# A change to a kernel

A Trainium2 kernel in raw Bass. Each change is traced through the code before it is run; then its result is given, and at the end why.

## The inputs

From the reference program:

~~~python
kernel_name = 'mk_xattn_seq_d2_seqx_r4_1b2e32'
~~~

The reference program's inputs, by name, type and shape:

~~~text
x: float32 [16, 128, 512]
ctx_2048: float32 [16, 128, 512]
mask_BxS2_ik0: int32 [16, 128]
mask_Bx1xSxS2_ff0: float32 [16, 1, 128, 128]
L0_xattn_q_w: float32 [512, 512]
L0_xattn_q_b: float32 [512]
L0_xattn_kv_w: float32 [512, 1024]
L0_xattn_kv_b: float32 [1024]
L0_xattn_out_w: float32 [512, 512]
L0_xattn_out_b: float32 [512]
L0_xattn_postnorm_w: float32 [512]
L0_xattn_mlp_w1: float32 [512, 2048]
L0_xattn_mlp_b1: float32 [2048]
L0_xattn_mlp_w2: float32 [2048, 512]
L0_xattn_mlp_b2: float32 [512]
L1_xattn_Wq: float32 [512, 512]
L1_xattn_bq: float32 [512]
L1_xattn_Wk: float32 [512, 128]
L1_xattn_bk: float32 [128]
L1_xattn_Wv: float32 [512, 128]
L1_xattn_bv: float32 [128]
L1_xattn_Wo: float32 [512, 512]
L1_xattn_bo: float32 [512]
L1_xattn_gamma: float32 [512]
L1_xattn_beta: float32 [512]
~~~

## The kernel

This version passes the check below. Parts that the changes do not touch are left out, as marked.

~~~python
from contextlib import ExitStack
import concourse.bass as bass
from concourse import mybir
F32 = mybir.dt.float32
F32R = mybir.dt.float32r
I32 = mybir.dt.int32
ALU = mybir.AluOpType
ACT = mybir.ActivationFunctionType
AX = mybir.AxisListType
B, R, H = 16, 128, 512
P = 128
KC = H // P
# ... lines 13 to 18 left out
NEWTON = 3
# ... lines 20 to 26 left out
class Walk:
    def __init__(self, per_step):
        self.per_step, self.n, self.it, self.steps = per_step, dict.fromkeys(per_step, 0), None, 0
    def enter(self, it, steps):
        self.it, self.steps, self.entered = it, steps, dict(self.n)
    def leave(self, iterations):
# ... lines 33 to 36 left out
        self.it = None
    def so_far(self, name, slots=1, slot=0):
        before = (self.n[name] - slot + slots - 1) // slots
        if self.it is not None:
            assert self.per_step[name] * self.steps % slots == 0
            before = before + self.it * (self.per_step[name] * self.steps // slots)
# ... lines 43 to 45 left out
        before = self.so_far(name, slots, slot)
# ... lines 47 to 52 left out
class Staging:
# ... lines 54 to 74 left out
    def load(self, sp, u):
        before = self.sharing(u)[:-1]
        if before:
            sp.wait_ge(self.split, self.splits(before[-1] + 1))
        for parts, cols, frm in self.units[u][1]:
            to = self.view(u)[parts]
            sp.dma_start(to if cols is None else to[:, :, cols], frm).then_inc(self.loaded[self.slot(u)], 16)
# ... lines 82 to 87 left out
    def take_lo(self, nc, dve, u, targets):
        for n, (view, (hi, lo)) in enumerate(targets):
            dve.wait_ge(self.hi, self.splits(u) + n + 1)
            nc.vector.tensor_tensor(lo, view(self.view(u)), hi.bitcast(F32), ALU.subtract)\
# ... lines 92 to 94 left out
def split_product(nc, out, stationary, moving, chunks, first=True, last=True):
    for k in range(chunks):
        for a, b in PASSES:
            mm = nc.tensor.matmul(out, stationary(a, k), moving(b, k),
                                  start=first and k == 0 and (a, b) == PASSES[0],
                                  stop=last and k == chunks - 1 and (a, b) == PASSES[-1])
    return mm
def xattn_kernel(nc, x, ctx_rows, key_mask, add_mask, q_w0, q_b0, kv_w0, kv_b0, out_w0, out_b0, post_w0,
                 w1, b1, w2, b2, Wq, bq, Wk, bk, Wv, bv, Wo, bo, gamma, beta, out):
    with ExitStack() as top:
        ident = top.enter_context(nc.sbuf_tensor("ident", [P, P], F32))
        kept_n = nc.dram_tensor("kept_n", [B, P, KC, R], F32, kind="Internal").ap()
        kept_y = nc.dram_tensor("kept_y", [B, R, H], F32, kind="Internal").ap()
        kept_c = nc.dram_tensor("kept_c", [B, 2, P, KC, R], F32, kind="Internal").ap()
# ... lines 109 to 116 left out
        J = [top.enter_context(nc.psum_tensor(f"J{j}", [P, 512], F32)) for j in range(2)]
# ... lines 118 to 139 left out
        ahead = [top.enter_context(nc.sbuf_tensor(f"{name}_1", [P, width], F32))
                 for name, width in (("bq_all", H), ("bo_all", H), ("nw_all", H), ("nb_all", H),
# ... lines 142 to 152 left out
        def load_ahead(sp):
# ... lines 154 to 158 left out
            for s in range(2):
                sp.dma_start(ahead[5 + s][:, :], add_mask[s, 0]).then_inc(loaded[f"mask_loaded{s}"], 16)
                sp.wait_ge(sems["c_stored"][s], 32 * (B // 2))
# ... lines 162 to 171 left out
def attention(nc, top, staging, L, ident, handed, banks, x, ctx_rows, mask, q_b, kv_b, o_b,
              norm_w, norm_b, out):
    S, J, O, T = banks
# ... lines 175 to 178 left out
    def sem(name):
        return top.enter_context(nc.semaphore(f"{name}_{L}"))
# ... lines 181 to 185 left out
    with st:
# ... lines 187 to 195 left out
        nw_all = sb("nw_all", [P, H])
# ... lines 197 to 201 left out
        else:
            nb_all = sb("nb_all", [P, H])
# ... lines 204 to 212 left out
        if L == 0:
            KT = [[sb(f"KT{i}{h}", [P, KC, keys], F32R) for h in HALVES] for i in range(2)]
            V = [sb(f"V{i}", [P, 2, H]) for i in range(2)]
# ... lines 216 to 218 left out
        else:
            Cn = sb("Cn", [P, KW1])
            KT = [[sb(f"KT{i}{h}", [P, 2, R], F32R) for h in HALVES] for i in range(2)]
            V = [sb(f"V{i}", [P, SB, 2, 32]) for i in range(2)]
# ... lines 223 to 229 left out
        res = sb("res", [P, H])
        nrm = sb("nrm", [P, H])
        stat = sb("stat", [P, 16])
        if L == 1:
            three_halves = sb("three_halves", [P, 1])
            fin = [sb(f"fin{i}", [P, H]) for i in range(2)]
        consts_loaded, zeroed, prepared = map(sem, ("consts_loaded", "zeroed", "prepared"))
        if L == 0:
            staging.views = [t[:, 2 * u:2 * u + 2, :].rearrange("p j n -> p (j n)")
                             for t in pr + [pT] for u in range(2)]
            rows_loaded = [sem(f"rows_loaded{i}") for i in range(2)]
        else:
            rows_loaded = sems["y_loaded"]
            c_loaded = [sem(f"c_loaded{i}") for i in range(2)]
            parity_ready, c_hi = sem("parity_ready"), sem("c_hi")
        mask_loaded = [sem(f"mask_loaded{i}") for i in range(2)]
        stored = [sem(f"stored{i}") for i in range(2)]
        J_full = [sem(f"J_full{i}") for i in range(2)]
        J_taken = [sem(f"J_taken{i}") for i in range(2)]
        S_full = [sem(f"S_full{i}") for i in range(SB)]
        S_taken = [sem(f"S_taken{i}") for i in range(SB)]
        O_full, O_taken, T_full, T_taken = map(sem, ("O_full", "O_taken", "T_full", "T_taken"))
        (resid_ready, madd_ready, hT_hi, bank_seen, p_ready, rec_ready, normed,
         aT_hi, q_hi, k_hi, summed, squared, small, guess_ready, newton, root_ready, nrm_ready, scaled, fin_ready) = map(
            sem, ("resid_ready", "madd_ready", "hT_hi", "bank_seen", "p_ready", "rec_ready", "normed",
                  "aT_hi", "q_hi", "k_hi", "summed", "squared", "small", "guess_ready", "newton",
                  "root_ready", "nrm_ready", "scaled", "fin_ready"))
        PER_STEP = dict(J=10 if L == 0 else 5, S=2 * ROUNDS, O=ROUNDS, T=2 - L, entry=1, hT=len(KINDS),
                        pair=2 * ROUNDS, bank=SB * ROUNDS, q=1, k=KC, aT=ROUNDS, done=1, normed=1,
                        newton=4 * NEWTON, c=1, cin=1, cT=1,
                        small=1 + 1 + 2 * NEWTON if L == 0 else 3 + 1)
# ... lines 261 to 433 left out
        def all_entries(eng, w, do):
# ... lines 435 to 439 left out
            with eng.Fori(0, (B - 4) // 2) as it:
                w.enter(it, 2)
                entry(do, it * 2 + 2, 0)
                entry(do, it * 2 + 3, 1)
                w.leave((B - 4) // 2)
            do["handover"]()
            entry(do, B - 2, 0, turned=False)
            entry(do, B - 1, 1, ahead=False, turned=False)
            if L == 1:
                do["norm"](B - 2, 0)
                do["affine"](B - 2, 0)
            do["probs"](B - 1, 1, 1)
            do["values"](B - 1, 1, 1)
            do["output"](B - 1, 1)
            if L == 1:
                do["moments"](B - 1, 1)
                do["root"](B - 1, 1)
            do["norm"](B - 1, 1)
            do["affine"](B - 1, 1)
            do["finish"](B - 1, 1)
            do["store"](B - 1, 1)
        with nc.Block() as block:
            @block.sync
            def _(sp):
# ... lines 464 to 522 left out
                if L == 0:
# ... lines 524 to 528 left out
                    vectors([(bq_all[:, :], q_b), (bo_all[:, :], o_b), (nw_all[:, :], norm_w),
# ... lines 530 to 539 left out
                else:
                    for s in range(2):
                        sp.wait_ge(sems["y_stored"][s], 16 * (B // 2))
                        sp.wait_ge(sems["c_stored"][s], 32 * (B // 2))
                        sp.nop().then_inc(stored[s], 16)
                    load_context(0, 0)
                    load_mask(0, 0)
                    vectors([(bq_all[:, :], q_b), (bo_all[:, :], o_b), (nw_all[:, :], norm_w), (nb_all[:, :], norm_b),
# ... lines 548 to 553 left out
                    def store_out(b, s):
                        sp.wait_ge(fin_ready, b + 1)
                        sp.dma_start(out[b], fin[s][:, :]).then_inc(stored[s], 16)
                    load(0, 0)
                    load(1, 1)
                    with sp.Fori(0, (B - 4) // 2) as it:
                        for s in range(2):
                            load(it * 2 + s + 2, s)
                            store_out(it * 2 + s, s)
                    for b in range(B - 4, B):
                        store_out(b, b % 2)
                    for s in range(2):
                        sp.wait_ge(stored[s], 16 * (B // 2 + 1))
            @block.gpsimd
            def _(pool):
# ... lines 569 to 583 left out
                if L == 1:
                    pool.nop().then_inc(scaled, 1)
                def normalise(b, s, r, pair):
                    slot = r % 2
                    pool.wait_ge(rec_ready, w.event("pair"))
                    for j in (2 * pair, 2 * pair + 1):
                        part = pr[slot][:, j, :].rearrange("p (h k) -> p h k", k=keys)
                        by = rec[slot][:, j * per_bank:(j + 1) * per_bank]
                        pool.tensor_tensor(part, part, by.unsqueeze(2).broadcast_to([P, per_bank, keys]),
                                           ALU.mult).then_inc(normed, 1)
                def residual(b, s):
# ... lines 595 to 598 left out
                    pool.tensor_tensor(resid[s][:, :], natural_rows[s][1], bo_all[:, :], ALU.add)\
                        .then_inc(resid_ready, 1)
                def root(b, s):
                    y, t, h = (stat[:, c:c + 1] for c in (2, 3, 10))
                    pool.wait_ge(guess_ready, b + 1)
                    for _ in range(NEWTON):
                        for to, in0, in1, op in ((t, y, y, ALU.mult), (t, t, h, ALU.mult),
                                                 (t, t, three_halves[:, :], ALU.add), (y, y, t, ALU.mult)):
# ... lines 607 to 609 left out
                def affine(b, s):
                    if L == 1:
                        _, n = w.use("done", 2)
                        pool.wait_ge(nrm_ready, b + 1)
                        pool.wait_ge(stored[s], (n + 1) * 16)
                        pool.tensor_tensor(fin[s][:, :], nrm[:, :], nw_all[:, :], ALU.mult).then_inc(scaled, 1)
                        pool.wait_ge(scaled, b + 2)
                        pool.tensor_tensor(fin[s][:, :], fin[s][:, :], nb_all[:, :], ALU.add)\
                            .then_inc(fin_ready, 1)
                all_entries(pool, w, engine_ops(normalise=normalise, residual=residual, root=root, affine=affine))
            @block.scalar
            def _(act):
# ... lines 622 to 653 left out
                def turn_context(b, s):
# ... lines 655 to 658 left out
                    for a in range(2):
                        last = nc.scalar.activation(KT[s][0][:, a, :], J[j][:, 0:R], ACT.Copy,
                                                    scale=parity[:, a:a + 1])
                    last.then_inc(c_hi, 1)
# ... lines 663 to 665 left out
                def exp(b, s, r, j):
# ... lines 667 to 670 left out
                    for h in range(per_bank):
                        part = pr[slot][:, j, h * keys:(h + 1) * keys]
                        at = slice(j * per_bank + h, j * per_bank + h + 1)
                        last = nc.scalar.activation(part, part, ACT.Exp, bias=nmax[slot][:, at], scale=-1.0,
                                                    accum_out=den[slot][:, at])
                    last.then_inc(p_ready, 1)
# ... lines 677 to 681 left out
                def output(b, s):
                    j, n = w.use("J", 2)
                    if L == 0:
                        act.wait_ge(J_taken[j], n + 1)
                        nc.scalar.activation(nrm[:, :], res[:, :], ACT.Square, accum_out=stat[:, 0:1])\
# ... lines 687 to 700 left out
            def _(dve):
                w = Walk(PER_STEP)
                if L == 1:
                    halves = ident[:, :].rearrange("p (m a d) -> p a m d", a=2, d=DH1)
                    for a in range(2):
                        last = nc.vector.tensor_reduce(parity[:, a:a + 1], halves[:, a], AX.XY, ALU.add)
                        last.then_inc(parity_ready, 1)
# ... lines 708 to 713 left out
                def turn_low(b, s, kind):
                    if L == 0 and kind == 0:
                        _, n = w.use("entry", 2)
                        dve.wait_ge(mask_loaded[s], (n + 1) * 16)
                        nc.vector.tensor_scalar(madd[s][:, 0:R], mrow[s][:, :], 0.0, NEG, ALU.is_equal,
                                                ALU.mult).then_inc(madd_ready, 1)
# ... lines 720 to 722 left out
                    nc.vector.tensor_tensor(hT[1][:, :, of_kind[kind], :],
                                            J[j][:, :].rearrange("p (k r) -> p k r", k=KC),
                                            hT[0][:, :, of_kind[kind], :].bitcast(F32), ALU.subtract)\
                        .then_inc(J_taken[j], 1)
                def query(b, s):
# ... lines 728 to 732 left out
                    if L == 0:
                        nc.vector.tensor_tensor(Qn[:, :], J[j][:, :], bq_all[:, :], ALU.add)\
                            .then_inc(J_taken[j], 1)
                    else:
                        def by_group(t):
                            return t[:, :].rearrange("p (g c d) -> p g c d", c=GROUPS1, d=DH1)
                        nc.vector.tensor_tensor(Qn[:, :].rearrange("p (c g d) -> p g c d", c=GROUPS1, d=DH1),
                                                by_group(J[j]), by_group(bq_all), ALU.add)\
                            .then_inc(J_taken[j], 1)
                def key(b, s, c):
# ... lines 743 to 745 left out
                    nc.vector.scalar_tensor_tensor(KT[s][1][:, c, :], J[j][:, 0:keys], bk_part[:, c, 0:1],
                                                   KT[s][0][:, c, :].bitcast(F32), ALU.add, ALU.subtract)\
                        .then_inc(J_taken[j], 1)
                def context(b, s):
                    j, n = w.use("J", 2)
                    dve.wait_ge(J_full[j], n + 1)
                    nc.vector.tensor_tensor(Cn[:, :], J[j][:, 0:KW1], bc_all[:, 0:KW1], ALU.add)
                    for a in range(2):
                        def heads(t):
                            return t[:, KW1:2 * KW1].rearrange("p (m a d) -> p a m d", a=2, d=DH1)[:, a]
                        last = nc.vector.tensor_tensor(V[s][:, :, a, a * DH1:(a + 1) * DH1],
                                                       heads(J[j]), heads(bc_all), ALU.add)
                    last.then_inc(J_taken[j], 1)
                def value(b, s, kind):
                    j, n = w.use("J", 2)
                    dve.wait_ge(J_full[j], n + 1)
                    nc.vector.tensor_tensor(V[s][:, kind, :], J[j][:, :],
                                            bkv_all[:, :].rearrange("p (f two) -> p f two", two=2)[:, :, 1],
                                            ALU.add).then_inc(J_taken[j], 1)
                def turn_query(b, s):
# ... lines 766 to 768 left out
                    nc.vector.scalar_tensor_tensor(QT[s][1][:, :, :], T[:, :].rearrange("p (k r) -> p k r", k=KC),
                                                   scale, QT[s][0][:, :, :].bitcast(F32), ALU.mult, ALU.subtract)\
                        .then_inc(T_taken, 1)
                def turn_context(b, s):
# ... lines 773 to 775 left out
                    for a in range(2):
                        last = nc.vector.scalar_tensor_tensor(
                            KT[s][1][:, a, :], J[j][:, 0:R], parity[:, a:a + 1],
                            KT[s][0][:, a, :].bitcast(F32), ALU.mult, ALU.subtract)
                    last.then_inc(J_taken[j], 1)
# ... lines 781 to 783 left out
                def mask(b, s, r, pair):
# ... lines 785 to 792 left out
                    for j in (2 * pair, 2 * pair + 1):
                        dve.wait_ge(S_full[j], n + 1)
                        dve.nop().then_inc(bank_seen, 1)
                        for h in range(per_bank):
                            cols = slice(h * keys, (h + 1) * keys)
                            last = nc.vector.tensor_tensor_reduce(
                                pr[slot][:, j, cols], S[j][:, cols], madd[s][:, :], -1.0, FAR, ALU.add,
                                ALU.min, nmax[slot][:, j * per_bank + h:j * per_bank + h + 1])
                        last.then_inc(S_taken[j], 1)
                def normalise(b, s, r, pair):
                    slot = r % 2
                    sums = slice(pair * 2 * per_bank, (pair + 1) * 2 * per_bank)
                    for j in range(2):
                        last = w.event("bank")
                    dve.wait_ge(p_ready, last)
# ... lines 808 to 813 left out
                def values(b, s, r):
# ... lines 815 to 820 left out
                    nc.vector.tensor_tensor(lo, result, hi.bitcast(F32), ALU.subtract).then_inc(O_taken, 1)
                added = []
                def output(b, s):
# ... lines 824 to 827 left out
                    nc.vector.tensor_tensor(res[:, :], J[j][:, :], resid[s][:, :], ALU.add)\
                        .then_inc(J_taken[j], 1)
                def guess():
                    m, y, t, h = (stat[:, c:c + 1] for c in (1, 2, 3, 10))
                    nc.vector.tensor_scalar(h, m, -0.5, None, ALU.mult)
# ... lines 833 to 835 left out
                    nc.vector.tensor_scalar(y.bitcast(I32), t.bitcast(I32), -1.0, float(0x5F3759DF), ALU.mult,
                                            ALU.add).then_inc(guess_ready, 1)
                def newton_steps():
                    y, t, h = (stat[:, c:c + 1] for c in (2, 3, 10))
                    for _ in range(NEWTON):
                        nc.vector.scalar_tensor_tensor(t, y, h, y, ALU.mult, ALU.mult).then_inc(small, 1)
                        dve.wait_ge(small, w.event("small"))
                        nc.vector.scalar_tensor_tensor(y, t, 1.5, y, ALU.add, ALU.mult).then_inc(small, 1)
                        dve.wait_ge(small, w.event("small"))
                def moments(b, s):
                    if L == 1:
                        dve.wait_ge(*added[0])
                        nc.vector.bn_stats(stat[:, 4:10], res[:, :]).then_inc(summed, 1)
                        dve.wait_ge(summed, b + 1)
                        mean_e, var_e, mean_o, var_o, gap, var = (
                            stat[:, c:c + 1] for c in (5, 6, 8, 9, 11, 12))
                        nc.vector.tensor_tensor(stat[:, 0:1], mean_e, mean_o, ALU.add)
                        nc.vector.scalar_tensor_tensor(var, var_e, H * EPS, var_o, ALU.add, ALU.add)
                        nc.vector.tensor_tensor(gap, mean_e, mean_o, ALU.subtract).then_inc(small, 1)
                        dve.wait_ge(small, w.event("small"))
                        nc.vector.tensor_scalar(stat[:, 0:1], stat[:, 0:1], 0.5, None, ALU.mult)
                        nc.vector.scalar_tensor_tensor(stat[:, 13:14], gap, 0.25, gap, ALU.mult, ALU.mult)\
                            .then_inc(small, 1)
                        dve.wait_ge(small, w.event("small"))
                        nc.vector.scalar_tensor_tensor(stat[:, 1:2], var, 1.0 / H, stat[:, 13:14], ALU.mult,
                                                       ALU.add).then_inc(small, 1)
                        dve.wait_ge(small, w.event("small"))
                        guess()
                def norm(b, s):
                    done = w.event("normed")
                    if L == 0:
                        dve.wait_ge(squared, done)
                        nc.vector.tensor_scalar(stat[:, 1:2], stat[:, 0:1], 1.0 / H, EPS, ALU.mult, ALU.add)\
# ... lines 869 to 871 left out
                        dve.wait_ge(guess_ready, done)
                        newton_steps()
                        nc.vector.scalar_tensor_tensor(nrm[:, :], res[:, :], stat[:, 2:3], nw_all[:, :],
                                                       ALU.mult, ALU.mult).then_inc(nrm_ready, 1)
                    else:
                        dve.wait_ge(root_ready, done)
                        dve.wait_ge(scaled, done)
                        nc.vector.tensor_scalar(nrm[:, :], res[:, :], stat[:, 0:1], stat[:, 2:3],
                                                ALU.subtract, ALU.mult).then_inc(nrm_ready, 1)
# ... lines 881 to 889 left out
            def _(pe):
# ... lines 891 to 979 left out
                    pe.wait_ge(O_taken, n)
                    for j in range(SB):
                        pe.wait_ge(S_taken[j], turned[r] + 1)
                    if L == 0:
                        for c in range(RC):
                            for kind in range(2):
                                for j in range(SB):
                                    head = 4 * (RC * r + c) + j
                                    at = (c * 2 + kind) * R
                                    mm = nc.tensor.matmul(O[32 * j:32 * (j + 1), c * R:(c + 1) * R],
                                                          V[s][:, kind, head * DH0:(head + 1) * DH0],
                                                          pT[:, j, at:at + R], start=kind == 0, stop=kind == 1)
                    else:
                        for a in range(2):
                            for j in range(SB):
                                mm = nc.tensor.matmul(O[32 * j:32 * (j + 1), 0:RC * R], V[s][:, j, a, :],
                                                      pT[:, j, a * RC * R:(a + 1) * RC * R],
                                                      start=a == 0, stop=a == 1)
                    mm.then_inc(O_full, 1)
                def output(b, s):
                    pe.wait_ge(O_taken, w.event("done") * ROUNDS)
                    j, n = w.use("J", 2)
                    pe.wait_ge(J_taken[j], n)
                    split_product(nc, J[j][:, :], lambda h, k: aT[s if L else 0][h][:, k, :], lambda h, k: wo[h][:, k, :], KC)\
                        .then_inc(J_full[j], 1)
                def finish(b, s):
                    if L == 0:
                        _, n = w.use("T")
                        pe.wait_ge(T_taken, n)
                        pe.wait_ge(nrm_ready, w.so_far("done"))
                        for k in range(KC):
                            mm = nc.tensor.transpose(T[:, k * R:(k + 1) * R], nrm[:, k * P:(k + 1) * P], ident[:, :])
                        mm.then_inc(T_full, 1)
                all_entries(pe, w, engine_ops(weights_ready=weights_ready, turn=turn, query=query, key=key, value=value,
                                              turn_query=turn_query, context=context, turn_context=turn_context,
                                              scores=scores, probs=probs, values=values, output=output,
                                              finish=finish, projected=projected))
class Entry:
    def __init__(self, n, it=None):
# ... lines 1019 to 1024 stand in the diff
        fixed = self.n * per + more
        return fixed if self.it is None else self.it * (2 * per) + fixed
    def uses(self, per):
        fixed = (self.n // 2 + 1) * per
        return fixed if self.it is None else self.it * per + fixed
    def index(self):
        return self.n if self.it is None else self.it * 2 + self.n
def wait(eng, sem, value):
    if not isinstance(value, int) or value > 0:
        eng.wait_ge(sem, value)
def at(b, ahead, operation, *which):
    e = b.plus(ahead)
    if e.exists():
        operation(e, *which)
def all_periods(eng, period):
    for n in range(-2, 4):
        period(Entry(n))
    with eng.Fori(0, (B - 6) // 2) as it:
        period(Entry(4, it))
        period(Entry(5, it))
    for n in range(B - 2, B + 2):
        period(Entry(n))
def second_attention(nc, top, staging, ident, handed, banks, mask, weights, ahead, cT0, loaded, out):
    S, G, O, T = banks
    PT = (O, T)
    (_, kept_y, kept_c), _, y_rows, sems = handed
    STEPS, EIGHT = ROUNDS * SB, 2 * SB
    scale = float(DH1) ** -0.5
    KW1 = KV1 * DH1
    st = ExitStack()
    def sb(name, shape, dt=F32):
        return st.enter_context(nc.sbuf_tensor(f"{name}_1", shape, dt))
    def sem(name):
        return top.enter_context(nc.semaphore(f"{name}_1"))
    with st:
        wq, wo, wc = weights
        bq_all, bo_all, nw_all, nb_all, bc_all = ahead[:5]
        madd = ahead[5:]
        parity = sb("parity", [P, 2])
        three_halves = sb("three_halves", [P, 1])
        cT = [cT0, [sb(f"cT1{h}", [P, KC, R], F32R) for h in HALVES]]
        resid = [sb(f"resid{i}", [P, H]) for i in range(2)]
        hT = [sb(f"hT{h}", [P, KC, R], F32R) for h in HALVES]
        Qn = sb("Qn", [P, H])
        QT = [[sb(f"QT{i}{h}", [P, KC, R], F32R) for h in HALVES] for i in range(2)]
        Cn = sb("Cn", [P, KW1])
        KT = [[sb(f"KT{i}{h}", [P, 2, R], F32R) for h in HALVES] for i in range(2)]
        V = [sb(f"V{i}", [P, SB, 2, 32]) for i in range(2)]
        pr = [sb(f"pr{k}", [P, 2 * RC, R]) for k in range(STEPS)]
        nmax = [sb(f"nmax{k}", [P, 2 * RC]) for k in range(STEPS)]
        den = [sb(f"den{r}", [P, RC * EIGHT]) for r in range(ROUNDS)]
        rec = [sb(f"rec{r}", [P, RC * EIGHT]) for r in range(ROUNDS)]
        wide = [sb(f"wide{r}", [P, RC * EIGHT, DH1]) for r in range(ROUNDS)]
        pT = [sb(f"pT{r}", [P, SB, RC, 2, R]) for r in range(ROUNDS)]
        an = [sb(f"an{r}", [P, RC * R]) for r in range(ROUNDS)]
        inv = [sb(f"inv{r}", [P, RC * R]) for r in range(ROUNDS)]
        aT = [[sb(f"aT{i}{h}", [P, KC, R], F32R) for h in HALVES] for i in range(2)]
        res, nrm = sb("res", [P, H]), sb("nrm", [P, H])
        stat = sb("stat", [P, 16])
        fin = [sb(f"fin{i}", [P, H]) for i in range(2)]
        y_loaded = sems["y_loaded"]
        consts_loaded = loaded["consts_loaded"]
        mask_loaded, c_loaded = ([loaded[f"{n}{i}"] for i in range(2)] for n in ("mask_loaded", "c_loaded"))
        prepared, parity_ready = map(sem, ("prepared", "parity_ready"))
        stored = [sem(f"stored{i}") for i in range(2)]
        turned, q_full, qt_full, c_full, ct_full, s_full, o_full, out_full = map(
            sem, ("turned", "q_full", "qt_full", "c_full", "ct_full", "s_full", "o_full", "out_full"))
# ... lines 1092 to 1098 stand in the diff
        summed, small, guess_ready, nrm_ready = map(sem, ("summed", "small", "guess_ready", "nrm_ready"))
        a_hi, a_ready, resid_ready, newton, root_ready, scaled, fin_ready = map(
            sem, ("a_hi", "a_ready", "resid_ready", "newton", "root_ready", "scaled", "fin_ready"))
        SMALL = 3
        HOME = dict(turn=1, query=1, turn_query=1, context=0, turn_context=0, inverse0=1, inverse1=0, values0=0,
                    values1=0, output=1)
        ORDER = (("inverse1", -1), ("turn_query", 1), ("values1", -1), ("turn", 2), ("context", 1), ("output", -1),
                 ("turn_context", 1), ("inverse0", 0), ("values0", 0), ("query", 2))
        EMPTIED = dict(turn=(h_ready, 1, 1), query=(q_added, 1, 1), turn_query=(q_ready, 1, 1), context=(c_ready, 1, 1),
                       turn_context=(k_ready, 1, 1), inverse0=(r_spread, 2, 1), inverse1=(r_spread, 2, 2),
                       values0=(a_scaled, 2, 1), values1=(a_scaled, 2, 2), output=(res_ready, 1, 1))
        def bank(use):
            return G[HOME[use]]
        with nc.Block() as block:
            @block.sync
            def _(sp):
                def load_context(e):
                    wait(sp, c_full, e.count(1, -1))
                    for h in range(2):
                        sp.dma_start(cT[e.s][h][:, :, :].bitcast(F32), kept_c[e.index(), h])\
                            .then_inc(c_loaded[e.s], 16)
                def load_mask(e):
                    wait(sp, masked, e.count(STEPS, -STEPS))
                    sp.dma_start(madd[e.s][:, :], mask[e.index(), 0]).then_inc(mask_loaded[e.s], 16)
                def load_rows(e):
                    sp.wait_ge(resid_ready, e.count(1, -1))
# ... lines 1125 to 1131 stand in the diff
                def period(b):
                    if not first_two(b.plus(2)):
                        at(b, 2, load_context)
                    if not first_two(b.plus(2)):
                        at(b, 2, load_rows)
                    if not first_two(b.plus(2)):
                        at(b, 2, load_mask)
                    at(b, -2, store)
                for s in range(2):
                    sp.wait_ge(sems["y_stored"][s], 16 * (B // 2))
                    sp.nop().then_inc(stored[s], 16)
                load_context(Entry(1))
                all_periods(sp, period)
                for s in range(2):
                    sp.wait_ge(stored[s], 16 * (B // 2 + 1))
            @block.gpsimd
            def _(pool):
                for s in range(2):
                    pool.memset(V[s][:, :, :, :], 0.0).then_inc(prepared, 1)
                pool.memset(three_halves[:, :], 1.5).then_inc(prepared, 1)
                pool.wait_ge(prepared, 3)
                pool.wait_ge(consts_loaded, 96)
                pool.nop().then_inc(scaled, 1)
                def residual(e):
                    wait(pool, res_ready, e.count(1, -1))
                    pool.wait_ge(y_loaded[e.s], e.uses(16))
                    pool.tensor_tensor(resid[e.s][:, :], y_rows[e.s][:, :], bo_all[:, :], ALU.add)\
                        .then_inc(resid_ready, 1)
                def attended(e, r):
                    if r == 0:
                        wait(pool, out_full, e.count(1, -1))
                    hi, lo = (t[:, RC * r:RC * (r + 1), :].rearrange("p c r -> p (c r)") for t in aT[e.s])
                    pool.wait_ge(a_scaled, e.count(ROUNDS, r + 1))
                    pool.nop().then_inc(a_seen, 1)
                    pool.tensor_copy(hi, an[r][:, :]).then_inc(a_hi, 1)
                    pool.wait_ge(a_hi, e.count(ROUNDS, r + 1))
                    pool.tensor_tensor(lo, an[r][:, :], hi.bitcast(F32), ALU.subtract).then_inc(a_ready, 1)
                def widen(e, r):
                    pool.wait_ge(rec_ready, e.count(ROUNDS, r + 1))
                    wait(pool, r_full, e.count(ROUNDS, r - 1))
                    pool.nop().then_inc(rec_seen, 1)
# ... lines 1173 to 1178 stand in the diff
                    for _ in range(NEWTON):
                        for to, in0, in1, op in ((t, y, y, ALU.mult), (t, t, h, ALU.mult),
                                                 (t, t, three_halves[:, :], ALU.add), (y, y, t, ALU.mult)):
                            step += 1
                            pool.tensor_tensor(to, in0, in1, op).then_inc(newton, 1)
# ... lines 1184 to 1189 stand in the diff
                    pool.wait_ge(scaled, e.count(1, 2))
                    pool.tensor_tensor(fin[e.s][:, :], fin[e.s][:, :], nb_all[:, :], ALU.add).then_inc(fin_ready, 1)
                def period(b):
                    at(b, -1, attended, 0)
                    at(b, -1, widen, 1)
                    at(b, -2, root)
                    at(b, -1, attended, 1)
                    at(b, -2, affine)
                    at(b, 0, widen, 0)
                    at(b, 1, residual)
                all_periods(pool, period)
            @block.scalar
            def _(act):
                def turn(e):
                    act.wait_ge(turned, e.count(1, 1))
                    nc.scalar.activation(hT[0][:, :, :], bank("turn")[:, :].rearrange("p (k r) -> p k r", k=KC), ACT.Copy)\
                        .then_inc(h_hi, 1)
                def turn_query(e):
                    act.wait_ge(qt_full, e.count(1, 1))
                    nc.scalar.activation(QT[e.s][0][:, :, :], bank("turn_query")[:, :].rearrange("p (k r) -> p k r", k=KC),
                                         ACT.Copy, scale=scale).then_inc(q_hi, 1)
                def turn_context(e):
                    act.wait_ge(ct_full, e.count(1, 1))
                    for a in range(2):
                        last = nc.scalar.activation(KT[e.s][0][:, a, :], bank("turn_context")[:, 0:R], ACT.Copy,
                                                    scale=parity[:, a:a + 1])
                    last.then_inc(k_hi, 1)
                def exp(e, k):
                    r, j = k // SB, k % SB
                    act.wait_ge(masked, e.count(STEPS, k + 1))
                    if j == 0:
                        wait(act, rec_ready, e.count(ROUNDS, r - 1))
                    for i in range(2 * RC):
                        at = (i // 2) * EIGHT + 2 * j + i % 2
                        last = nc.scalar.activation(pr[k][:, i, :], pr[k][:, i, :], ACT.Exp, bias=nmax[k][:, i:i + 1],
                                                    scale=-1.0, accum_out=den[r][:, at:at + 1])
                    last.then_inc(exped, 1)
                def copy(e, k):
                    r, j = k // SB, k % SB
                    act.wait_ge(p_full[k % 2], e.count(SB, k // 2 + 1))
# ... lines 1230 to 1256 left out
            def _(dve):
                halves = ident[:, :].rearrange("p (m a d) -> p a m d", a=2, d=DH1)
                for a in range(2):
                    nc.vector.tensor_reduce(parity[:, a:a + 1], halves[:, a], AX.XY, ALU.add).then_inc(parity_ready, 1)
                def turn(e):
                    dve.wait_ge(h_hi, e.count(1, 1))
                    nc.vector.tensor_tensor(hT[1][:, :, :], bank("turn")[:, :].rearrange("p (k r) -> p k r", k=KC),
                                            hT[0][:, :, :].bitcast(F32), ALU.subtract).then_inc(h_ready, 1)
                def query(e):
# ... lines 1266 to 1268 left out
                    nc.vector.tensor_tensor(Qn[:, :].rearrange("p (c g d) -> p g c d", c=GROUPS1, d=DH1),
                                            by_group(bank("query")), by_group(bq_all), ALU.add).then_inc(q_added, 1)
                def turn_query(e):
                    dve.wait_ge(q_hi, e.count(1, 1))
                    nc.vector.scalar_tensor_tensor(QT[e.s][1][:, :, :], bank("turn_query")[:, :].rearrange("p (k r) -> p k r", k=KC),
                                                   scale, QT[e.s][0][:, :, :].bitcast(F32), ALU.mult, ALU.subtract)\
                        .then_inc(q_ready, 1)
                def context(e):
# ... lines 1277 to 1279 left out
                    nc.vector.tensor_tensor(Cn[:, :], bank("context")[:, 0:KW1], bc_all[:, 0:KW1], ALU.add)
                    for a in range(2):
                        last = nc.vector.tensor_tensor(V[e.s][:, :, a, a * DH1:(a + 1) * DH1],
                                                       heads(bank("context"), a), heads(bc_all, a), ALU.add)
                    last.then_inc(c_ready, 1)
                def turn_context(e):
                    dve.wait_ge(k_hi, e.count(1, 1))
                    for a in range(2):
                        last = nc.vector.scalar_tensor_tensor(
                            KT[e.s][1][:, a, :], bank("turn_context")[:, 0:R], parity[:, a:a + 1],
                            KT[e.s][0][:, a, :].bitcast(F32), ALU.mult, ALU.subtract)
                    last.then_inc(k_ready, 1)
                def mask_max(e, k):
                    j = k % SB
                    if k == 0:
                        dve.wait_ge(mask_loaded[e.s], e.uses(16))
# ... lines 1296 to 1298 left out
                    dve.nop().then_inc(scores_seen, 1)
                    for i in range(2 * RC):
                        last = nc.vector.tensor_tensor_reduce(
                            pr[k][:, i, :], S[j][:, i * R:(i + 1) * R], madd[e.s][:, :], -1.0, FAR, ALU.add, ALU.min,
                            nmax[k][:, i:i + 1])
                    last.then_inc(masked, 1)
                def invert(e, r):
                    dve.wait_ge(exped, e.count(STEPS, SB * r + SB))
                    wait(dve, rec_wide, e.count(ROUNDS, r - 1))
                    nc.vector.reciprocal(rec[r][:, :], den[r][:, :]).then_inc(rec_ready, 1)
                def copy(e, k):
                    r, j = k // SB, k % SB
                    dve.wait_ge(p_full[k % 2], e.count(SB, k // 2 + 1))
                    wait(dve, o_full, e.count(ROUNDS, r - 1))
                    nc.vector.tensor_copy(pT[r][:, j, :, :, :].rearrange("p c a k -> p (c a k)"), PT[k % 2][:, :])\
                        .then_inc(copied[k % 2], 1)
                def attended(e, r):
                    dve.wait_ge(o_full, e.count(ROUNDS, r + 1))
                    wait(dve, a_ready, e.count(ROUNDS, r - 1))
                    dve.wait_ge(r_spread, e.count(ROUNDS, r + 1))
                    nc.vector.tensor_tensor(an[r][:, :], bank(f"values{r}")[:, 0:RC * R], inv[r][:, :], ALU.mult)\
                        .then_inc(a_scaled, 1)
                def output(e):
                    dve.wait_ge(out_full, e.count(1, 1))
                    wait(dve, nrm_ready, e.count(1))
                    dve.wait_ge(resid_ready, e.count(1, 1))
                    nc.vector.tensor_tensor(res[:, :], bank("output")[:, :], resid[e.s][:, :], ALU.add).then_inc(res_ready, 1)
                def moments(e):
                    m, y, t, h = (stat[:, c:c + 1] for c in (1, 2, 3, 10))
                    dve.wait_ge(res_ready, e.count(1, 1))
                    nc.vector.bn_stats(stat[:, 4:10], res[:, :]).then_inc(summed, 1)
                    dve.wait_ge(summed, e.count(1, 1))
                    dve.nop().then_inc(moments_seen, 1)
                    nc.vector.bn_aggr(stat[:, 0:2], stat[:, 4:10]).then_inc(small, 1)
                    dve.wait_ge(small, e.count(SMALL, 1))
                    nc.vector.tensor_scalar(stat[:, 11:12], m, EPS, None, ALU.add).then_inc(small, 1)
                    dve.wait_ge(small, e.count(SMALL, 2))
                    nc.vector.tensor_scalar(h, stat[:, 11:12], -0.5, None, ALU.mult)
                    nc.vector.tensor_scalar(t.bitcast(I32), stat[:, 11:12].bitcast(I32), 1, None,
                                            ALU.logical_shift_right).then_inc(small, 1)
# ... lines 1339 to 1345 stand in the diff
                                            ALU.subtract, ALU.mult).then_inc(nrm_ready, 1)
                def period(b):
                    at(b, 0, mask_max, 1)
                    at(b, -1, attended, 0)
                    at(b, 0, mask_max, 2)
                    at(b, -1, copy, 6)
                    at(b, -1, invert, 1)
                    at(b, 0, mask_max, 3)
                    at(b, 1, query)
                    at(b, -2, moments)
                    at(b, 0, copy, 0)
                    at(b, 1, turn_query)
                    at(b, 0, mask_max, 4)
                    at(b, -1, attended, 1)
                    at(b, 0, mask_max, 5)
                    at(b, 2, turn)
                    at(b, 0, mask_max, 6)
                    at(b, 1, context)
                    at(b, -2, norm)
                    at(b, 0, invert, 0)
                    at(b, 0, mask_max, 7)
                    at(b, 0, copy, 2)
                    at(b, 1, turn_context)
                    at(b, 0, copy, 3)
                    at(b, -1, output)
                    at(b, 0, copy, 4)
                    at(b, 1, mask_max, 0)
                dve.wait_ge(consts_loaded, 96)
                dve.wait_ge(prepared, 3)
                all_periods(dve, period)
            @block.tensor
            def _(pe):
                def free(use, e):
                    at_ = [name for name, _ in ORDER].index(use)
                    b = e.plus(-ORDER[at_][1])
                    for back in range(1, 3 * len(ORDER)):
                        periods, n = divmod(at_ - back, len(ORDER))
                        name, ahead = ORDER[n]
                        user = b.plus(periods + ahead)
# ... lines 1385 to 1388 left out
                def turn(e):
                    pe.wait_ge(y_loaded[e.s], e.uses(16))
# ... lines 1391 to 1406 left out
                def context(e):
                    pe.wait_ge(c_loaded[e.s], e.uses(32))
# ... lines 1409 to 1435 left out
                def inverse(e, r):
                    free(f"inverse{r}", e)
                    pe.wait_ge(rec_wide, e.count(ROUNDS, r + 1))
# ... lines 1439 to 1486 left out
def mlp(nc, top, staging, handed, S, J, x, b1, b2, up, load_ahead, late):
    (kept_n, kept_y, _), n_in, y_rows, sems = handed
    PAIRS, PR = B // 2, 2 * R
# ... lines 1490 to 1494 left out
    def sem(name):
        return top.enter_context(nc.semaphore(f"{name}_m"))
    with st:
# ... lines 1498 to 1505 left out
        consts_loaded = sem("consts_loaded")
        J_full = [sem(f"J_full{i}") for i in range(2)]
        J_taken = [sem(f"J_taken{i}") for i in range(2)]
        A_full = [sem(f"A_full{i}") for i in range(4)]
        A_taken = [sem(f"A_taken{i}") for i in range(4)]
        resid_loaded = [sem(f"resid_loaded{t}") for t in range(2)]
        resid_ready = [sem(f"resid_ready{t}") for t in range(2)]
        n_hi, n_split, g_hi, g_split = map(sem, ("n_hi", "n_split", "g_hi", "g_split"))
# ... lines 1514 to 1522 left out
        def all_pairs(eng, w, prepare, pair):
            prepare(0, 0)
            pair(0, 0, True, True)
            with eng.Fori(0, (PAIRS - 2) // 2) as it:
                w.enter(it, 2)
                pair(it * 2 + 1, 1, True, False)
                pair(it * 2 + 2, 0, True, False)
                w.leave((PAIRS - 2) // 2)
            pair(PAIRS - 1, 1, False, False)
        with nc.Block() as block:
            @block.sync
            def _(sp):
# ... lines 1535 to 1552 left out
                for s in range(2):
                    sp.wait_ge(sems["n_stored"][s], 16 * (B // 2))
# ... lines 1555 to 1562 left out
                with sp.Fori(0, (PAIRS - 2) // 2) as it:
                    load_residual(it * 2 + 1, 1, it + 2)
                    load_n(it * 2 + 2)
                    load_residual(it * 2 + 2, 0, it + 2)
                    load_n(it * 2 + 3)
# ... lines 1568 to 1575 left out
            def _(pool):
                pool.wait_ge(consts_loaded, 32)
                with pool.Fori(0, PAIRS) as i:
                    for t in range(2):
                        pool.wait_ge(resid_loaded[t], i * 16 + 16)
                        pool.tensor_tensor(resid[t][:, :], resid[t][:, :], b2_all[:, :], ALU.add)\
# ... lines 1582 to 1610 left out
            def _(dve):
# ... lines 1612 to 1614 left out
                def prepare(i, t):
                    dve.wait_ge(n_hi, w.event("n"))
                    nc.vector.tensor_tensor(nT[t][1][:, :, :], n_in[:, :, :],
                                            nT[t][0][:, :, :].bitcast(F32), ALU.subtract).then_inc(n_split, 1)
                def pair(i, t, ahead, first):
# ... lines 1620 to 1622 left out
                    for f in range(FC):
# ... lines 1624 to 1627 left out
                        nc.vector.tensor_tensor(gs[slot][1][:, :], g[slot][:, :], gs[slot][0][:, :].bitcast(F32),
                                                ALU.subtract).then_inc(g_split, 1)
# ... lines 1630 to 1634 left out
                    for r in range(2):
# ... lines 1636 to 1640 left out
                        nc.vector.tensor_tensor(y_out[r][:, :], S[bank][:, :], resid[r][:, :], ALU.add)\
# ... lines 1642 to 1681 left out
_OUTS = [((B, R, H), "float32")]
# ... lines 1683 to 1699 left out
~~~

## The check

Each version is built for the chip and then run in the instruction-level simulator with its race detector on. The run must end, and the outputs must be finite and agree with the reference within bounds. A version can fail by a data race, a semaphore race, a deadlock, NaN or inf, wrong values, a read of memory that it has not written, or a refusal by the build. The simulator fills memory that was never written with NaN and refuses most reads of bytes that still belong to an earlier tile.

## Change 1, to the kernel above

~~~diff
--- before.py
+++ after.py
@@ -1019,6 +1019,8 @@
         self.n, self.it, self.s = n, it, n % 2
     def plus(self, d):
         return Entry(self.n + d, self.it)
+    def last(self):
+        return self.it is None and self.n == B - 1
     def exists(self):
         return self.it is not None or 0 <= self.n < B
     def count(self, per, more=0):
@@ -1092,7 +1094,7 @@
         p_full, copied = ([sem(f"{n}{i}") for i in range(2)] for n in ("p_full", "copied"))
         r_full, r_spread = map(sem, ("r_full", "r_spread"))
         a_seen, rec_seen, moments_seen, scores_seen = map(sem, ("a_seen", "rec_seen", "moments_seen", "scores_seen"))
-        rec_wide = sem("rec_wide")
+        rec_wide, last_step, last_ready = map(sem, ("rec_wide", "last_step", "last_ready"))
         h_hi, q_hi, k_hi, exped = map(sem, ("h_hi", "q_hi", "k_hi", "exped"))
         h_ready, q_added, q_ready, c_ready, k_ready, masked, rec_ready, a_scaled, res_ready = map(
             sem, ("h_ready", "q_added", "q_ready", "c_ready", "k_ready", "masked", "rec_ready", "a_scaled", "res_ready"))
@@ -1125,7 +1127,10 @@
                     sp.wait_ge(turned, e.count(1, -1))
                     sp.dma_start(y_rows[e.s][:, :], kept_y[e.index()]).then_inc(y_loaded[e.s], 16)
                 def store(e):
-                    sp.wait_ge(fin_ready, e.count(1, 1))
+                    if e.last():
+                        sp.wait_ge(last_ready, 1)
+                    else:
+                        sp.wait_ge(fin_ready, e.count(1, 1))
                     sp.dma_start(out[e.index()], fin[e.s][:, :]).then_inc(stored[e.s], 16)
                 def first_two(e):
                     return e.it is None and e.n < 2
@@ -1173,6 +1178,8 @@
                     pool.tensor_copy(wide[r][:, :, :], rec[r][:, :].unsqueeze(2).broadcast_to([P, RC * EIGHT, DH1]))\
                         .then_inc(rec_wide, 1)
                 def root(e):
+                    if e.last():
+                        return
                     y, t, h = (stat[:, c:c + 1] for c in (2, 3, 10))
                     pool.wait_ge(guess_ready, e.count(1, 1))
                     step = 0
@@ -1184,6 +1191,8 @@
                             pool.wait_ge(newton, e.count(4 * NEWTON, step))
                     pool.nop().then_inc(root_ready, 1)
                 def affine(e):
+                    if e.last():
+                        return
                     pool.wait_ge(nrm_ready, e.count(1, 1))
                     pool.wait_ge(stored[e.s], e.uses(16))
                     pool.tensor_tensor(fin[e.s][:, :], nrm[:, :], nw_all[:, :], ALU.mult).then_inc(scaled, 1)
@@ -1339,7 +1348,26 @@
                     dve.wait_ge(small, e.count(SMALL, 3))
                     nc.vector.tensor_scalar(y.bitcast(I32), t.bitcast(I32), -1.0, float(0x5F3759DF), ALU.mult,
                                             ALU.add).then_inc(guess_ready, 1)
+                    if e.last():
+                        finish_last(e)
+                def finish_last(e):
+                    y, t, h = (stat[:, c:c + 1] for c in (2, 3, 10))
+                    dve.wait_ge(guess_ready, e.count(1, 1))
+                    for step in range(NEWTON):
+                        nc.vector.scalar_tensor_tensor(t, y, h, y, ALU.mult, ALU.mult).then_inc(last_step, 1)
+                        dve.wait_ge(last_step, 2 * step + 1)
+                        nc.vector.scalar_tensor_tensor(y, t, 1.5, y, ALU.add, ALU.mult).then_inc(last_step, 1)
+                        dve.wait_ge(last_step, 2 * step + 2)
+                    dve.wait_ge(scaled, e.count(1, 1))
+                    dve.wait_ge(stored[e.s], e.uses(16))
+                    nc.vector.scalar_tensor_tensor(nrm[:, :], res[:, :], stat[:, 0:1], nw_all[:, :],
+                                                   ALU.subtract, ALU.mult).then_inc(last_step, 1)
+                    dve.wait_ge(last_step, 2 * NEWTON + 1)
+                    nc.vector.scalar_tensor_tensor(fin[e.s][:, :], nrm[:, :], y, nb_all[:, :],
+                                                   ALU.mult, ALU.add).then_inc(last_ready, 1)
                 def norm(e):
+                    if e.last():
+                        return
                     dve.wait_ge(root_ready, e.count(1, 1))
                     dve.wait_ge(scaled, e.count(1, 1))
                     nc.vector.tensor_scalar(nrm[:, :], res[:, :], stat[:, 0:1], stat[:, 2:3],
~~~

### Trace

1. The diff, hunk by hunk.
   - `Entry.last()`: true for `it is None and n == 15`.
   - Two semaphores, `last_step` and `last_ready`, join `rec_wide`.
   - SP `store`: the last entry waits `last_ready >= 1` instead of `fin_ready`.
   - Pool `root` and `affine`: return at once for the last entry.
   - DVE `moments`: calls the new `finish_last`, which does Newton on `stat` columns 2, 3, 10 and writes `nrm` and `fin[1]`. DVE `norm` returns for the last entry.

2. Which calls see the last entry? `all_periods` runs n = -2..3, then `Fori(0, 5)` with `Entry(4, it)` and `Entry(5, it)` (indices 4 to 13), then 14, 15, 16, 17. The operations `moments`, `norm`, `root`, `affine` and `store` all have offset -2. At b = 13 inside the loop they work on index 11; at 14, 15, 16 and 17 on 12, 13, 14 and 15. In-loop entries carry `it`, so `last()` is False there even where `plus` reaches index 15 for loads. Entry 15 at offset -2 is met only at the static b = 17, so producer and consumer take the same branch on all three engines.

3. Python scope: `moments` calls `finish_last`, defined just after it in the same function. The call happens in `all_periods(dve, period)`, after both definitions. `NEWTON` is a module constant, 3.

4. `dve.wait_ge(guess_ready, e.count(1, 1))`: count = 15 + 1 = 16. `moments` increments `guess_ready` once per entry, 0 to 15, making 16, and the last increment sits on the instruction just before the call. It can be met and covers the write of y. The Trainium skill's VectorE page warns that back-to-back VectorE instructions do not make a read-after-write safe without a semaphore; this wait gives one. Column h is written by an earlier instruction of the same in-order queue, ahead of the t write that increments `small` to 48. `dve.wait_ge(small, e.count(SMALL, 3))`, with 45 + 3 = 48, stands before the y write.

5. Newton, by hand. Step 0: t = (y·h)·y = -0.5·v·y², `last_step` 1, wait 1; y = (t + 1.5)·y, `last_step` 2, wait 2. Step 2 ends at 6, wait 6. Each read of t or y follows a wait on its write. Only DVE increments `last_step`, and each wait follows the sole increment that can meet it. The formula is the one Pool evaluates as (t·h + 1.5)·y, with the same h = -0.5·(m + EPS).

6. Is Pool still using `stat`? Pool's last `root` is entry 14, at b = 16. `norm(14)` waits `root_ready >= 15`, which follows Pool's twelve Newton instructions and their waits. DVE reaches `moments(15)` at b = 17, after `norm(14)`, so Pool's accesses to columns 2, 3 and 10 are finished. `norm(14)` itself reads columns 0 and 2; `output(15)` at the end of b = 16 waits `nrm_ready >= 15`, which orders that read before the rewrite. Closed.

7. Does `nrm` get overwritten while Pool reads it for entry 14? `dve.wait_ge(scaled, e.count(1, 1))` asks 16. `scaled` gets 1 from Pool's initial nop and one per `affine` 0 to 14, hence 16, the last being on the `fin = nrm * nw_all` instruction of entry 14. The value 16 is reached exactly when that read of `nrm` completes. `affine(14)` waits `nrm_ready >= 15`, given by `norm(14)`, which precedes `moments(15)` on DVE. No cycle.

8. Is `fin[1]` free? `e.uses(16)` = (7 + 1)·16 = 128. `stored[1]` has 16 from the SP nop plus seven stores, entries 1, 3, ..., 13: 16 + 112 = 128. It is met only after store 13 has landed in full. The DMA page warns about two DMAs in flight on one semaphore; here Pool's `affine(13)` waited for 112 before store 13 could be issued, and store 15 comes after `last_ready`, so only one is in flight. Pool's two writes to `fin[1]` for entry 13 precede store 13 through `fin_ready >= 14`. Write after write across engines is ordered.

9. The final arithmetic. `nrm = (res - stat0)·nw_all`, `last_step` 7, wait `2 * NEWTON + 1` = 7; then `fin = nrm·y + nb_all`. Column 0 is the mean from `bn_aggr`, waited through `small` 46; `res` was waited by `res_ready >= 16`. This equals ((res - mean)·y)·nw + nb up to rounding. `nw_all` and `nb_all` are covered on DVE by `dve.wait_ge(consts_loaded, 96)` before `all_periods`. Operands are fp32 SBUF tiles and `[P, 1]` scalars, all from partition 0, so the different-quadrant hazard does not arise.

10. Store 15: SP waits `last_ready >= 1`, whose only increment is on the `fin` write. Store 14 earlier waits `fin_ready >= 15`, and `affine` 0 to 14 gives 15. SP's final waits ask 16·9 = 144 on each parity: 16 + 8·16 = 144, met.

11. Do dropped increments starve anyone? For entry 15 the lost ones are `newton`, `root_ready`, `nrm_ready`, `scaled` and `fin_ready`. Among the printed consumers with the largest targets, `output(15)` asks `nrm_ready` 15, available; `affine(14)` asks `scaled` 16, available; `root(14)` asks `newton` up to 180, available. The ACT and PE lines left out cannot be checked. Pool order at b = 16 is `attended(15, 1)`, then `affine(14)`; the former needs DVE's `attended(15, 1)`, before `norm(14)` on DVE, so that chain runs forward.

12. Space: no buffer is added. Two semaphores are added; the printed names of this block come to about fifty and the full total is partly hidden, while the core has 256.

13. Weighing: nothing found breaks. The riskiest new access is DVE's write of `fin[1]`, formerly Pool's job, closed by `dve.wait_ge(stored[e.s], e.uses(16))` at 128; next is the `nrm` overwrite, closed by `scaled` at 16. The forecast is that the version passes.

Verdict before the run: it passes the check (chance of passing: 93 in 100).

### Result

The version passed the check. It also gave the right result on a Trainium2 chip.

## Why change 1 passed

A near version failed with a semaphore race:

~~~text
SemaphoreRace: DVE (I-7895) increments semaphore 238:fin_ready_1 from 15 to 16 and is not ordered after SP (I-5830)'s wait for it >= 15, which can be met by Pool (I-6318) (incremented it to 15) and also by this update: on hardware the wait may pass after either.
~~~

From that version to this one:

~~~diff
--- before.py
+++ after.py
@@ -1095,5 +1095,5 @@
         r_full, r_spread = map(sem, ("r_full", "r_spread"))
         a_seen, rec_seen, moments_seen, scores_seen = map(sem, ("a_seen", "rec_seen", "moments_seen", "scores_seen"))
-        rec_wide, last_step = sem("rec_wide"), sem("last_step")
+        rec_wide, last_step, last_ready = map(sem, ("rec_wide", "last_step", "last_ready"))
         h_hi, q_hi, k_hi, exped = map(sem, ("h_hi", "q_hi", "k_hi", "exped"))
         h_ready, q_added, q_ready, c_ready, k_ready, masked, rec_ready, a_scaled, res_ready = map(
@@ -1128,5 +1128,8 @@
                     sp.dma_start(y_rows[e.s][:, :], kept_y[e.index()]).then_inc(y_loaded[e.s], 16)
                 def store(e):
-                    sp.wait_ge(fin_ready, e.count(1, 1))
+                    if e.last():
+                        sp.wait_ge(last_ready, 1)
+                    else:
+                        sp.wait_ge(fin_ready, e.count(1, 1))
                     sp.dma_start(out[e.index()], fin[e.s][:, :]).then_inc(stored[e.s], 16)
                 def first_two(e):
@@ -1362,5 +1365,5 @@
                     dve.wait_ge(last_step, 2 * NEWTON + 1)
                     nc.vector.scalar_tensor_tensor(fin[e.s][:, :], nrm[:, :], y, nb_all[:, :],
-                                                   ALU.mult, ALU.add).then_inc(fin_ready, 1)
+                                                   ALU.mult, ALU.add).then_inc(last_ready, 1)
                 def norm(e):
                     if e.last():
~~~

The place where this change could most easily break is the hand-off of the last entry's `fin` to SP. Pool makes `fin_ready` 15 with entry 14's `affine`, and SP's `store` of entry 14 waits `fin_ready >= 15`. The last entry is now finished by DVE, and nothing orders DVE's final write after SP's wait for 15: `finish_last` waits on `guess_ready`, `last_step`, `scaled` and `stored[1]`, and `scaled` reaches 16 on `affine(14)`'s first instruction, before the add that increments `fin_ready`.

The near version put `.then_inc(fin_ready, 1)` on DVE's write. Its message names that case: DVE's increment from 15 to 16 is not ordered after SP's wait for 15, which Pool's increment meets and DVE's could too. If DVE's came first, store 14 could be released before Pool's add had finished `fin[0]`.

This version gives the DVE write its own semaphore: `.then_inc(last_ready, 1)`, met by `sp.wait_ge(last_ready, 1)` under `if e.last():`. `fin_ready` is again incremented by Pool alone, and `last_ready` has one increment and one wait. The deciding rule, that a wait which one engine's increment can meet must not be one that an unordered increment from another engine can meet in its place, comes from the message.

The trace in hindsight. The forecast was right. Step 10 decided it: `last_ready` has its "only increment" on the DVE write, and `fin_ready` gets exactly 15 from Pool. It did not spell out the two-engine race that the separate semaphore avoids; step 13 ranked the `fin[1]` and `nrm` writes as riskier instead. Their counts hold: `stored[1]` 16 + 7·16 = 128, `scaled` 1 + 15 = 16, final `stored` 16 + 8·16 = 144. Step 11 said openly that ACT and PE lines are left out; the pass settles that no dropped increment starves them in the simulator, and the chip run gave the right result too. Step 12's semaphore total was partly hidden; the build accepted it.

To carry over. When the last iteration's producer moves to another engine, check whether its increment on a shared semaphore is ordered, for every earlier wait on that semaphore, after the wait or after the increments that the wait counted; a separate semaphore with one increment and one wait removes the question.
